# A change to a kernel

A Trainium2 kernel in raw Bass. Each change is traced through the code before it is run; then its result is given, and at the end why.

## The inputs

The reference program's inputs, by name, type and shape:

~~~text
L0_attn_hidden_states: float32 [8, 512, 128]
L0_attn_Wq: float32 [128, 128]
L0_attn_Wk: float32 [128, 128]
L0_attn_Wv: float32 [128, 128]
L0_attn_Wlr: float32 [32, 128]
L0_attn_Wg: float32 [128, 128]
L0_attn_Wo: float32 [128, 128]
L0_attn_cq: float32 [128, 4]
L0_attn_ck: float32 [128, 4]
L0_attn_cv: float32 [128, 4]
L0_attn_W_in_init: float32 [1, 4, 16, 8]
L0_attn_W_out_init: float32 [1, 4, 16, 8]
L0_attn_ln_g: float32 [8]
L0_attn_ln_b: float32 [8]
L0_ffn_W_router: float32 [8, 128]
L0_ffn_W_gate: float32 [8, 512, 128]
L0_ffn_W_up: float32 [8, 512, 128]
L0_ffn_W_down: float32 [8, 128, 512]
L1_attn_in_proj_w: float32 [128, 512]
L1_attn_conv_w: float32 [256, 1, 4]
L1_attn_conv_b: float32 [256]
L1_attn_x_proj_w: float32 [256, 96]
L1_attn_dt_proj_w: float32 [64, 256]
L1_attn_dt_proj_b: float32 [256]
L1_attn_A_log: float32 [256, 16]
L1_attn_D_param: float32 [256]
L1_attn_out_proj_w: float32 [256, 128]
L1_ffn_gate_w: float32 [128, 8]
L1_ffn_gate_b: float32 [8]
L1_ffn_w1: float32 [8, 128, 512]
L1_ffn_b1: float32 [8, 512]
L1_ffn_w2: float32 [8, 512, 128]
L1_ffn_b2: float32 [8, 128]
~~~

## The kernel

This version passes the check below. Parts that the changes do not touch are left out, as marked.

~~~python
from contextlib import ExitStack
import concourse.bass as bass
from concourse import mybir
F32 = mybir.dt.float32
BF16 = mybir.dt.bfloat16
I32 = mybir.dt.int32
U32 = mybir.dt.uint32
ALU = mybir.AluOpType
ACT = mybir.ActivationFunctionType
AX_X = mybir.AxisListType.X
P = 128
B, L, D = 8, 512, 128
T = B * L
NT = T // P
G4 = NT // 4
H, HD, DI, CH = 16, 8, 4, 16
NCH = L // CH
E = 8
# ... lines 19 to 22 left out
CAP = int(1.25 * T / E)
CT = CAP // P
DIN, NS, DTR = 256, 16, 64
XD = DTR + 2 * NS
GD = DIN // P
# ... lines 28 to 32 left out
PARTS = ((0, SPLIT), (SPLIT, L))
EPS = 1e-5
SKIP = 1 << 20
def bc(ap, axis, n):
    a = ap.unsqueeze(axis)
    shape = list(a.shape)
    shape[axis] = n
# ... lines 40 to 64 left out
    def wait(self, n=None):
# ... lines 66 to 68 left out
    def link(self, ins):
        self.mark(ins)
        self.wait()
# ... lines 72 to 78 left out
def build(nc, d):
    with ExitStack() as ctx:
# ... lines 81 to 91 left out
        slots_x1 = dram("slots_x1", [E * CAP, D])
        slots_y1 = dram("slots_y1", [E * CAP, D])
        bc_scr = dram("bc_scr", [2 * 2 * NS, L])
        ps = ctx.enter_context(nc.psum_tensor("ps", [P, 8, 512], F32))
# ... lines 96 to 102 left out
        xn = sb("xn", [P, NT, D])
# ... lines 104 to 107 left out
        wproj = sb("wproj", [P, 4 * P])
# ... lines 109 to 116 left out
        cv = sb("cv", [P, 4, L])
        gateT = sb("gateT", [P, T])
        K = sb("K", [P, HD, L])
        V = sb("V", [P, HD, L])
        Q = sb("Q", [P, HD, L])
        O = sb("O", [P, HD, L])
        nrm = sb("nrm", [P, 2, L])
        LR = sb("LR", [P, 2, L])
# ... lines 125 to 132 left out
        sl_put = sb("sl_put", [P, 2, NT], I32)
# ... lines 134 to 145 left out
        route = Dispatch(O[:]), Dispatch(Q[:])
# ... lines 147 to 152 left out
        r = Region(xn[:])
# ... lines 154 to 158 left out
        LZ = r.take(2, L)
# ... lines 160 to 168 left out
        oT = (wu_a[:, E * F - B * SPLIT:E * F].rearrange("p (b t) -> p b t", b=B),
              wd_a[:, E * F - B * (L - SPLIT):E * F].rearrange("p (b t) -> p b t", b=B))
        gate_bt = gateT[:].rearrange("p (b t) -> p b t", b=B)
        groups = [(k, half) for k in range(L // P) for half in range(2)]
# ... lines 173 to 183 left out
        X = sb("X", [P, 2 * DI * HD])
        r = Region(wproj[:])
        KK, VC = r.take(2 * CH, HD), r.take(CH, HD)
        WI, WO = sb("WI", [P, 2, DI * HD]), sb("WO", [P, 2, DI * HD])
        MK, MQ, ZK, ZQ = (sb(n, [P, CH]) for n in ("MK", "MQ", "ZK", "ZQ"))
        M2, M3, Z2, Z3 = (sb(n, [P, 2 * DI]) for n in ("M2", "M3", "Z2", "Z3"))
        GR = sb("GR", [P, 4, DI * HD])
        seg = sb("seg", [P, DI * HD, CH + 1])
        r = Region(wg_a[:])
        w_inp, w_x1, w_dt1, w_o1 = r.take(2 * DIN), r.take(GD, XD), r.take(DIN), r.take(GD, D)
        conv_b1, dt_b1, d_1 = r.take(GD), r.take(GD), r.take(GD)
        a_neg, w_rt1, b_rt1, b_e1, b_e2 = r.take(GD, NS), r.take(E), r.take(E), r.take(E, FC), r.take(E)
        w_e2_odd, xg1_odd = r.take(FC, D), r.take(CT, D)
        w_cv = r.take(CONV, DIN)
        cw_rows = wu_a[:, 0:CONV * DIN].rearrange("p (k d) -> p k d", k=CONV)
        r = Region(wu_a[:])
        w_e1_even, w_e1_odd, w_e2_even, hid1 = r.take(F), r.take(F), r.take(FC, D), r.take(FC, CAP)
        r = Region(wd_a[:])
        xg1_even, xgT1, yg1, dA_far = r.take(CT, D), r.take(CAP), r.take(CT, D), r.take(4, L)
        w_e1, w_e2, xg1 = (w_e1_even, w_e1_odd), (w_e2_even, w_e2_odd), (xg1_even, xg1_odd)
        even_odd = [Region(K[:]), Region(gateT[:])]
        h1, res1, del1, dh1 = ([r.take(GD, L) for r in even_odd] for _ in range(4))
        r = Region(V[:])
        xd1, dA_near, sp1 = r.take(L), r.take(4, L), r.take(GD, L)
        r = Region(Q[:])
        st_g1, yc_g0, yo_g1 = r.take(2, L), r.take(4, L), r.take(2, L)
        r = Region(nrm[:])
        ye_g1 = r.take(L)
        st_g0 = LR[:]
        d_diag = upper[:], GR[:].rearrange("p a b -> p (a b)")
        yo_g1 = yo_g1[:, 0, :], yo_g1[:, 1, :], flat(seg[:])[:, 0:L]
        b_rows = cv[:]
        c_first = O[:].rearrange("p e t -> p (e t)").rearrange("p (n t) -> p n t", t=L)
        c_later = xn[:].rearrange("p i c -> p (i c)").rearrange("p (n t) -> p n t", t=L)
        def c_rows(c):
            return c_later if c else c_first
        yT1 = xgT1
        y1_first = K[:].rearrange("p e t -> p (e t)").rearrange("p (i c) -> p i c", c=D)
        def dA(k):
            return (dA_near, dA_far)[k // 4 % 2][:, k % 4, :]
        s1 = O[:].rearrange("p e t -> p (e t)")
        x_loaded = sem("x_loaded")
        w_loaded = sem("w_loaded")
        we_loaded = sem("we_loaded")
        consts_ready = sem("consts_ready")
        pool_order = sem("pool_order")
        zeroed = sem("zeroed")
        dve_order = sem("dve_order")
        act_order = sem("act_order")
        ln_var = sem("ln_var")
        ln_std = sem("ln_std")
        xn_ready = sem("xn_ready")
        xnT_ps = sem("xnT_ps")
        xnT_copied = sem("xnT_copied")
        proj_ps = sem("proj_ps")
        gate_ps = sem("gate_ps")
        lr_ps = sem("lr_ps")
        tap_first = sem("tap_first")
        taps_ready = sem("taps_ready")
        conv_done = sem("conv_done")
        silu_done = sem("silu_done")
        gate_copied = sem("gate_copied")
        lr_copied = sem("lr_copied")
        stored = [sem(f"stored{i}") for i in range(4)]
        lr_stored = [sem(f"lr_stored{k}") for k in range(2)]
        heads_loaded = sem("heads_loaded")
        squared = sem("squared")
        norm2 = sem("norm2")
        norm_root = sem("norm_root")
        lr_in = sem("lr_in")
        lr_log = sem("lr_log")
        logits_ps = sem("logits_ps")
        logits_ready = sem("logits_ready")
        probs_ready = sem("probs_ready")
        mask_ready = sem("mask_ready")
        ranks_ps = sem("ranks_ps")
        slots_ready = sem("slots_ready")
# ... lines 261 to 307 left out
        scattered1 = sem("scattered1")
# ... lines 309 to 315 left out
        sp_ready = sem("sp_ready")
        delta_ready = sem("delta_ready")
        b_used = sem("b_used")
        dA_ready = sem("dA_ready")
        scanned = sem("scanned")
        yc_ready = sem("yc_ready")
        bc_stored = sem("bc_stored")
        b_loaded = [sem(f"b_loaded{k}") for k in range(2)]
        inject0 = sem("inject0")
        dh_made = sem("dh_made")
        c_loaded = [sem(f"c_loaded{k}") for k in range(2)]
        y_paired = sem("y_paired")
        diag_ready = sem("diag_ready")
        y0_used = sem("y0_used")
        y1_used = sem("y1_used")
        yt_ready = sem("yt_ready")
        s1_ps = sem("s1_ps")
        s1_copied = sem("s1_copied")
        e1_loaded = [sem(f"e1_loaded{k}") for k in range(2)]
        moe_ps = sem("moe_ps")
        moe_out = sem("moe_out")
        y1_stored = sem("y1_stored")
        y1_gathered = [sem(f"y1_gathered{g}") for g in range(G4)]
        y1_scaled = sem("y1_scaled")
        own_g0 = sem("own_g0")
        own_g1 = sem("own_g1")
        out_ready = sem("out_ready")
        sp_log = sem("sp_log")
        sp_abs = sem("sp_abs")
        sp_exp = sem("sp_exp")
        res_ready = sem("res_ready")
        dh_ready = sem("dh_ready")
# ... lines 348 to 353 stand in the diff
            if not (isinstance(v, int) and v <= 0):
                eng.wait_ge(s, v)
        LAST = B - 1
        LAST_ORDER = (0, 1, 4, 5, 6, 2, 3, 7)
        def own(c):
            return c in (0, LAST)
        def product(c, g, n):
            if n < 0:
                c, n = c - 1, n + NS
            if own(c):
                return (own_g0, own_g1)[g], (NS if c else 0) + n + 1
            return (yc_ready, yc_g1_ready)[g], (c - 1) * NS + n + 1
        UNITS = NS // 2 + 1
        def units(c):
            return NS if own(c) else UNITS
        def units_before(c):
            return NS + (c - 1) * UNITS if c else 0
        def unit_ready(c, u):
            if own(c):
                return product(c, 1, u)
            if u < UNITS - 2:
                return y_paired, (c - 1) * (UNITS - 2) + u + 1
            return product(c, 1, u + NS - UNITS)
# ... lines 377 to 384 stand in the diff
        def delta_bank(r, g):
            return 6 if r else 7 - g
        def pq_of(eng, c):
            return eng.tensor_tensor(PQ, bc(Q[:, :, bass.ds(c * CH, CH)], 2, DI),
                                     bc(WI[:, 1, :].rearrange("p (D e) -> p e D", D=DI), 3, CH), ALU.mult)
        def op_of(eng):
            return eng.tensor_tensor(OP, bc(EQ, 2, HD), CS.rearrange("p (D e) l -> p D e l", D=DI)[:, :, :, 1:CH + 1], ALU.mult)
        block = ctx.enter_context(nc.Block())
        @block.sync
        def _(sp):
            for g in range(4):
                sp.dma_start(x[:, 8 * g:8 * g + 8, :],
                             d["x"].rearrange("(i p) c -> p i c", p=P)[:, 8 * g:8 * g + 8, :]).then_inc(x_loaded, 16)
            for dst, src in ((wproj[:], "wproj"), (wlr[:], "wlr"), (wo[:], "wo"),
                             (taps[:].rearrange("p a b -> p (a b)"), "taps"), (ln_gb[:], "ln_gb"), (wrt[:], "wrt"),
                             (X[:], "state0")):
                sp.dma_start(dst, d[src]).then_inc(w_loaded, 16)
            for dst, src in ((wg_a, "wg_a"), (wu_a, "wu_a"), (wd_a, "wd_a")):
                sp.dma_start(dst[:], d[src]).then_inc(we_loaded, 16)
            def heads_load(b):
                for w, dst in ((1, K), (2, V), (0, Q)):
                    cu = 3 * b + w
                    sp.wait_ge(stored[cu % 4], 16 * (cu // 4 + 1))
                    sp.dma_start(dst[b * H:(b + 1) * H, :, :],
                                 qkv_scr[w].rearrange("(h e) (b t) -> b h e t", h=H, b=B)[b]).then_inc(heads_loaded, 16)
                sp.wait_ge(lr_stored[b % 2], 16 * (b // 2 + 1))
                sp.dma_start(LZ[b * H:(b + 1) * H, :, :],
                             lr_scr.rearrange("(h j) (b t) -> b h j t", h=H, b=B)[b]).then_inc(heads_loaded, 16)
            sp.wait_ge(xn_ready, NT)
            for cu in range(NCU):
                b, w = divmod(cu, 3)
                sp.wait_ge(silu_done, cu + 1)
                sp.dma_start(qkv_scr[w, :, b * L:(b + 1) * L], cv[:, cu % 4, :]).then_inc(stored[cu % 4], 16)
                if w == 0 and b >= 1:
                    sp.wait_ge(lr_copied, b)
                    sp.dma_start(lr_scr[:, (b - 1) * L:b * L], LR[0:2 * H, (b - 1) % 2, :]).then_inc(lr_stored[(b - 1) % 2], 16)
# ... lines 421 to 423 left out
            sp.dma_start(lr_scr[:, (B - 1) * L:B * L], LR[0:2 * H, (B - 1) % 2, :]).then_inc(lr_stored[(B - 1) % 2], 16)
# ... lines 425 to 432 left out
            with sp.Fori(1, ROUTED_STEPS - 1) as c:
                for k in range(TPS):
                    sp.wait_ge(xg_used, c * TPS + (k + 1))
                    sp.dma_start(xg[:, k, :], slots_x[bass.ds((c + 1) * (TPS * P) + k * P, P), :]).then_inc(xg_loaded[k], 16)
                    sp.wait_ge(y_copied, c * TPS + (k + 2 - TPS))
                    sp.dma_start(slots_y[bass.ds((c - 1) * (TPS * P) + k * P, P), :], yg[:, k, :]).then_inc(y_stored[k], 16)
# ... lines 439 to 448 left out
            def turn(n):
                lo, hi = PARTS[n]
                sp.wait_ge(o_ready, n + 1)
                sp.dma_start(o_scr[n].rearrange("p (e t) -> p e t", e=HD), O[:, :, lo:hi]).then_inc(o_stored, 16)
# ... lines 453 to 460 left out
            def expert_loads(e, k):
                sp.dma_start(w_e1[k], d["w_e1"][bass.ds(e * P, P), :]).then_inc(e1_loaded[k], 16)
                sp.dma_start(flat(w_e2[k]), d["w_e2"][:, bass.ds(e * FC * D, FC * D)]).then_inc(e1_loaded[k], 16)
                sp.dma_start(xg1[k], slots_x1[bass.ds(e * CAP, CAP), :].rearrange("(i p) c -> p i c", p=P)).then_inc(e1_loaded[k], 16)
            def expert_store(e):
                sp.wait_ge(moe_out, e * PIECES + PIECES)
                sp.dma_start(slots_y1[bass.ds(e * CAP, CAP), :].rearrange("(i p) c -> p i c", p=P), yg1).then_inc(y1_stored, 16)
            def bc_store(r):
                sp.wait_ge(xd_copied, r + 1)
                sp.dma_start(bc_scr[2 * NS * (r % 2):2 * NS * (r % 2 + 1), :], xd1[DTR:XD, :]).then_inc(bc_stored, 16)
            def b_load(c, q):
                if q == 0:
                    sp.wait_ge(bc_stored, 16 * (c + 1))
                since(sp, b_used, c * NS + 2 * q - 2)
                pair = bc_scr.rearrange("(q n) t -> q (n t)", n=2)
                at = NS * (c % 2) + q
                sp.dma_start(b_rows[:, 2 * (q % 2):2 * (q % 2) + 2, :].rearrange("p n t -> p (n t)"),
                             pair[at:at + 1, :].partition_broadcast(P).rearrange("p o t -> p (o t)")).then_inc(b_loaded[q % 2], 16)
            def c_load(c, q):
                if q == 0:
                    sp.wait_ge(bc_stored, 16 * (c + 1))
                if 4 * c + q >= 2:
                    sp.wait_ge(*product(c, 1, 4 * q - 5))
                four = bc_scr.rearrange("(q n) t -> q (n t)", n=4)
                at = NS // 2 * (c % 2) + NS // 4 + q
                sp.dma_start(c_rows(c)[:, 4 * (q % 2):4 * (q % 2) + 4, :].rearrange("p n t -> p (n t)"),
                             four[at:at + 1, :].partition_broadcast(P).rearrange("p o t -> p (o t)")).then_inc(c_loaded[q % 2], 16)
            def row(c):
                for n in range(NS):
                    if n % 2 == 0 and n < NS - 2:
                        b_load(c, n // 2 + 1)
                    if n == 1 and c:
# ... lines 493 to 507 stand in the diff
                    for q in (piece_units(c, n - 1) if n else piece_units(c - 1, NS - 1) if c else ()):
                        e, p = divmod(q, PIECES)
                        if p == PIECES - 1:
                            expert_store(e)
                            if e + 2 < E:
                                expert_loads(e + 2, e % 2)
            bc_store(0)
            b_load(0, 0)
            c_load(0, 0)
            c_load(0, 1)
            for c in range(B):
                row(c)
            for k, g in enumerate(LAST_ORDER):
                sp.wait_ge(out_ready, k + 1)
                sp.dma_start(d["out"].rearrange("(i p) c -> p i c", p=P)[:, 4 * g:4 * g + 4, :], x[:, 4 * g:4 * g + 4, :]).then_inc(out_stored, 16)
            sp.wait_ge(out_stored, 16 * G4)
        @block.gpsimd
        def _(pool):
            o = Order(pool, pool_order)
            o.mark(pool.memset(ident[:], 0.0))
            o.mark(pool.memset(ones[:], 1.0))
            o.mark(pool.memset(zero, 0.0))
            o.mark(pool.memset(first_of_e[:], 1.0))
            o.link(pool.memset(seg[:], 1.0))
            pool.affine_select(out=ident[:], in_=ident[:], compare_op=ALU.not_equal, fill=1.0, base=0,
                               pattern=[[-1, P]], channel_multiplier=1).then_inc(consts_ready, 1)
            pool.affine_select(out=upper[:], in_=ones[:], compare_op=ALU.is_ge, fill=0.0, base=0,
                               pattern=[[1, P]], channel_multiplier=-1).then_inc(consts_ready, 1)
            pool.iota(iota_e[:], [[1, E]], base=0, channel_multiplier=0,
                      allow_small_or_imprecise_dtypes=True).then_inc(consts_ready, 1)
            pool.iota(iota_t[:], [[1, TILES_A]], base=0, channel_multiplier=0,
                      allow_small_or_imprecise_dtypes=True).then_inc(consts_ready, 1)
# ... lines 540 to 544 left out
            for r in range(E * CAP // (4 * P)):
                pool.dma_start(slots_x1[r * 4 * P:(r + 1) * 4 * P, :].rearrange("(p i) c -> p (i c)", p=P),
                               zero).then_inc(zeroed, 16)
            pool.wait_ge(zeroed, ZEROED)
            pool.wait_ge(slots_ready, 1)
            pool.wait_ge(xn_ready, NT)
            def scatter(lo, hi):
                for i in range(lo, hi):
                    for j in range(2):
                        pool.indirect_dma_start(out=slots_x, out_offset=bass.IndirectOffsetOnAxis(ap=sl_put[:, j, i:i + 1], axis=0),
                                                in_=xn[:, i, :], in_offset=None).then_inc(scattered, 16)
            tiles_before = NT // 2 - 2
            scatter(0, tiles_before)
            for c in range(FIRST):
                pool.wait_ge(rec_k, c + 1)
                scatter(tiles_before + (NT - tiles_before) * c // FIRST, tiles_before + (NT - tiles_before) * (c + 1) // FIRST)
            def q_product(c):
                pool.wait_ge(p3_ready, c)
                pool.wait_ge(q_ps, c)
                pq_of(pool, c).then_inc(pq_ready, 1)
            def o_product(c):
                pool.wait_ge(qh_ready, c + 1)
                pool.wait_ge(o_ps, c + 1)
                op_of(pool).then_inc(op_ready, 1)
            q_product(FIRST)
            with pool.Fori(FIRST, AFTER - 1) as c:
                o_product(c)
                q_product(c + 1)
            o_product(AFTER - 1)
            q_product(AFTER)
            def gather(lo, hi):
                for i in range(lo, hi):
                    for j, dst in enumerate((xn[:], xnT[:].rearrange("p (i c) -> p i c", c=D))):
                        pool.indirect_dma_start(out=dst[:, i, :], out_offset=None, in_=slots_y,
                                                in_offset=bass.IndirectOffsetOnAxis(ap=sl_put[:, j, i:i + 1], axis=0)
                                                ).then_inc(y_gathered[i // 4], 16)
            for k in range(TPS):
                pool.wait_ge(y_stored[k], 16 * (ROUTED_STEPS + 1))
            beside = 5
            for c in range(AFTER, NCH - 1):
                gather(beside * (c - AFTER), beside * (c - AFTER) + 2)
                o_product(c)
                q_product(c + 1)
                gather(beside * (c - AFTER) + 2, beside * (c + 1 - AFTER))
# ... lines 589 to 607 stand in the diff
                        pool.wait_ge(c_loaded[n // 4 % 2], c * 32 + (n // 8 * 16 + 16))
                    cn = c_rows(c)[:, n % 8, :]
                    pool.wait_ge(scanned, c * (GD * NS) + (GD * n + 1))
                    pool.wait_ge(y0_used, c * NS + (n - 3))
                    pool.tensor_tensor(yc_g0[:, n % 4, :], st_g0[:, n % 2, :], cn, ALU.mult).then_inc(yc_ready, 1)
                    u = n // 2 if n < NS - 2 else n - NS + UNITS
                    whole = n % 2 or n >= NS - 2
                    y = yo_g1[(units_before(c) + u) % 3] if whole else ye_g1
                    pool.wait_ge(scanned, c * (GD * NS) + (GD * n + 2))
                    if whole:
                        pool.wait_ge(y1_used, units_before(c) + u - 2)
                    else:
                        since(pool, y_paired, (c - 1) * (UNITS - 2) + u)
                    pool.tensor_tensor(y, st_g1[:, n % 2, :], cn, ALU.mult).then_inc(yc_g1_ready, 1)
                    if n % 2 and n < NS - 2:
                        pool.wait_ge(*product(c, 1, n))
                        pool.tensor_tensor(y, y, ye_g1, ALU.add).then_inc(y_paired, 1)
                    if n in (10, 11):
# ... lines 626 to 635 stand in the diff
            pool.wait_ge(inp_ps, B * 2 * GD)
            pool.wait_ge(scanned, LAST * GD * NS)
            pool.wait_ge(y0_used, LAST * NS)
            pool.wait_ge(y1_used, units_before(LAST))
            for g in LAST_ORDER:
                if g == 2:
                    pool.wait_ge(s1_ps, LAST)
                for i in range(4 * g, 4 * g + 4):
                    for j, dst in enumerate((y1_first, xnT[:].rearrange("p (i c) -> p i c", c=D))):
                        pool.indirect_dma_start(out=dst[:, i, :], out_offset=None, in_=slots_y1,
                                                in_offset=bass.IndirectOffsetOnAxis(ap=sl_get[:, j, i:i + 1], axis=0)
                                                ).then_inc(y1_gathered[g], 16)
        @block.tensor
        def _(pe):
            pe.wait_ge(consts_ready, 6)
            def logits(layer, tiles, w):
                for i in tiles:
                    m = pe.matmul(ps[:, logit_bank[layer], i * E:(i + 1) * E], xnT[:, i * P:(i + 1) * P], w, start=True, stop=True)
                return m
            def ranks(layer):
                pe.wait_ge(mask_ready, layer + 1)
                mk = route[layer].mask.rearrange("p i e -> p (i e)")
                pe.matmul(ps[:, rank_bank[layer], 0:NT * E], upper[:], mk, start=True, stop=True).then_inc(ranks_ps, 1)
                pe.matmul(ps[:, logit_bank[layer], 0:NT * E], ones[:], mk, start=True, stop=True).then_inc(ranks_ps, 1)
            for g in range(G4):
                if g >= 2:
                    pe.wait_ge(xnT_copied, g - 1)
                for j in range(4):
                    i = 4 * g + j
                    pe.wait_ge(xn_ready, i + 1)
                    t = pe.transpose(ps[:, g % 2, j * P:(j + 1) * P], xn[:, i, :], ident[:])
                t.then_inc(xnT_ps, 1)
            pe.wait_ge(w_loaded, 16 * 7)
            for b in range(B):
                rhs = xnT[:, b * L:(b + 1) * L]
                pe.wait_ge(xnT_copied, b + 1)
                for w in range(3):
# ... lines 673 to 675 left out
                    pe.matmul(ps[:, 2 + cu % 4, :], wproj[:, w * P:(w + 1) * P], rhs, start=True, stop=True).then_inc(proj_ps, 1)
# ... lines 677 to 679 left out
                pe.matmul(ps[:, 6, :], wproj[:, 3 * P:4 * P], rhs, start=True, stop=True).then_inc(gate_ps, 1)
# ... lines 681 to 684 left out
            pe.wait_ge(slots_ready, 1)
# ... lines 686 to 690 left out
            def up(c, k):
                n0 = c * TPS - FIRST * TPS
                off = pe.value_load(texp_i[0:1, bass.ds(n0 + k, 1)], min_val=0, max_val=(E - 1) * F)
                pe.wait_ge(xgT_copied, n0 + (k + 1))
                pe.matmul(ps[:, 1 + 2 * k, :], xgT[:, k, :], wg_a[:, bass.ds(off, F)], start=True, stop=True).then_inc(gu_ps, 1)
                pe.matmul(ps[:, 2 + 2 * k, :], xgT[:, k, :], wu_a[:, bass.ds(off, F)], start=True, stop=True).then_inc(gu_ps, 1)
# ... lines 697 to 701 left out
            def down(c, k):
                n0 = c * TPS - FIRST * TPS
                off = pe.value_load(texp_i[0:1, bass.ds(n0 + k, 1)], min_val=0, max_val=(E - 1) * F)
                pe.wait_ge(hidT_copied, n0 + (k + 1))
                pe.wait_ge(y_copied, n0 + (k + 1))
                for f in range(FC):
                    m = pe.matmul(ps[:, 0, 0:D], hidT[:, k, f * P:(f + 1) * P],
                                  wd_a[:, bass.ds(off + f * D, D)], start=(f == 0), stop=(f == FC - 1))
# ... lines 710 to 755 left out
            def o_mean(n, bank):
                lo, hi = PARTS[n]
                pe.wait_ge(o_copied, hi // CH + 1)
                over_e(O[:, :, lo:hi], bank, hi - lo).then_inc(o_mean_ps, 1)
# ... lines 760 to 769 left out
            def turn(g):
                pe.wait_ge(xn_ready, NT + 4 * g + 4)
                pe.wait_ge(s_used, g + 1)
                for j, i in enumerate(group_tiles(g)):
                    t = pe.transpose(ps[:, group_bank[g], j * P:(j + 1) * P], xn[:, i, :], ident[:])
# ... lines 775 to 799 left out
            def piece(q):
# ... lines 801 to 809 left out
                elif p < 10:
                    f, half = divmod(p - 2, 2)
                    m = pe.matmul(bank[:, 0:CAP // 2], w_e1[k][:, f * P:(f + 1) * P],
                                  xgT1[:, half * (CAP // 2):(half + 1) * (CAP // 2)], start=True, stop=True)
                elif p < 12:
                    half = p - 10
                    for f in range(FC):
                        m = pe.matmul(bank[:, 0:CAP // 2], w_e2[k][:, f, :],
                                      hid1[:, f, half * (CAP // 2):(half + 1) * (CAP // 2)], start=(f == 0), stop=(f == FC - 1))
# ... lines 819 to 822 left out
            def inner(r, g):
                bank = ps[:, in_bank(r, g), :]
                if g < GD:
                    for sh in range(CONV):
                        m = pe.matmul(bank[:, sh:L], w_cv[:, CONV - 1 - sh, g * P:(g + 1) * P], xnT[:, r * L:(r + 1) * L - sh],
                                      start=(sh == 0), stop=(sh == CONV - 1))
                else:
                    m = pe.matmul(bank, w_inp[:, g * P:(g + 1) * P], xnT[:, r * L:(r + 1) * L], start=True, stop=True)
# ... lines 831 to 838 left out
            def sum_g0(c, n):
                if n == 0:
                    since(pe, s1_copied, c)
# ... lines 842 to 928 left out
        def _(act):
# ... lines 930 to 936 left out
            for g in range(G4):
                act.wait_ge(xnT_ps, g + 1)
                act.activation(xnT[:, g * 512:(g + 1) * 512], ps[:, g % 2, :], ACT.Copy).then_inc(xnT_copied, 1)
# ... lines 940 to 943 left out
            for cu in range(NCU):
# ... lines 945 to 948 left out
                act.activation(cv[:, cu % 4, :], ps[:, 2 + cu % 4, :], ACT.Copy, scale=taps[:, w, 3:4]).then_inc(tap_first, 1)
                if cu >= 1:
                    silu(cu - 1)
                if w == 2:
                    act.wait_ge(gate_ps, b + 1)
                    act.activation(gateT[:, b * L:(b + 1) * L], ps[:, 6, :], ACT.Copy).then_inc(gate_copied, 1)
# ... lines 955 to 957 left out
                    act.activation(LR[0:2 * H, b % 2, :], ps[0:2 * H, 7, :], ACT.Copy).then_inc(lr_copied, 1)
# ... lines 959 to 976 left out
            def xT(c, k):
                act.wait_ge(xg_used, c * TPS - (FIRST * TPS - k - 1))
                act.activation(xgT[:, k, :], ps[:, 0, 0:P], ACT.Copy).then_inc(xgT_copied, 1)
# ... lines 980 to 982 left out
            def hT(c, k):
                act.wait_ge(hidT_ps, c * TPS - (FIRST * TPS - k - 1))
                act.activation(hidT[:, k, :], ps[:, 1 + 2 * k, :], ACT.Copy).then_inc(hidT_copied, 1)
            def y(c, k):
                act.wait_ge(y_ps, c * TPS - (FIRST * TPS - k - 1))
                act.wait_ge(y_stored[k], c * 16 - (FIRST - 1) * 16)
                act.activation(yg[:, k, :], ps[:, 0, 0:D], ACT.Copy).then_inc(y_copied, 1)
            def o_copy(c):
                act.wait_ge(o_ps, c + 2)
                act.activation(O[:, :, bass.ds(c * CH, CH)], ps[:, 7, 0:HD * CH].rearrange("p (d l) -> p d l", d=HD), ACT.Copy).then_inc(o_copied, 1)
            def packed(a, c, n):
                return a[:, :, bass.ds(c * CH, n * CH)].rearrange("p e t -> p t e")
            def step(c, here, before=False, after=False, start=False, last=False, early=None, late=None):
# ... lines 996 to 1011 left out
                if not last:
                    act.activation(VC, packed(V, c, 1), ACT.Copy).then_inc(v_packed, 1)
                    act.activation(KK, packed(K, c, 2), ACT.Copy).then_inc(k_packed, 1)
# ... lines 1015 to 1023 left out
                if not last:
# ... lines 1025 to 1030 left out
                if not last:
                    act.activation(VV.rearrange("p j (e l) -> p e j l", e=HD),
                                   V[:, :, bass.ds(c * CH, 2 * CH)].rearrange("p e (j l) -> p e j l", j=2), ACT.Copy).then_inc(v_pair, 1)
# ... lines 1034 to 1049 left out
            def o_square(n):
                lo, hi = PARTS[n]
                act.wait_ge(o_centred, n + 1)
                act.activation(o_sq[:, :, 0:hi - lo], O[:, :, lo:hi], ACT.Square).then_inc(o_squared, 1)
# ... lines 1054 to 1066 left out
            def decay_rates():
                act.wait_ge(w1_loaded, 16 * N_W1)
                o.link(act.activation(a_neg, a_neg, ACT.Exp))
                o.link(act.activation(a_neg, a_neg, ACT.Copy, scale=-1.0))
# ... lines 1071 to 1074 left out
            step(NCH - 1, False, last=True)
            o_copy(NCH - 1)
            def mix_silus(gs):
                for g in gs:
                    act.wait_ge(mix_ready, g + 1)
                    v = xn[:, 4 * g:4 * g + 4, :]
# ... lines 1081 to 1085 left out
            def xnT_copy(g):
                k, half = groups[g]
                act.wait_ge(xnT_ps, G4 + g + 1)
                act.activation(xnT[:].rearrange("p (b k t) -> p k b t", b=B, k=4)[:, k, 4 * half:4 * half + 4, :],
                               ps[:, group_bank[g], :].rearrange("p (b t) -> p b t", b=4), ACT.Copy).then_inc(xnT_copied, 1)
# ... lines 1091 to 1115 left out
            def piece(q):
# ... lines 1117 to 1119 left out
                if p < 2:
                    w = min(4, CT - 4 * p) * P
                    i = act.activation(xgT1[:, 4 * p * P:4 * p * P + w], bank[:, 0:w], ACT.Copy)
                elif p < 10:
                    f, half = divmod(p - 2, 2)
                    i = act.activation(hid1[:, f, half * (CAP // 2):(half + 1) * (CAP // 2)], bank[:, 0:CAP // 2], ACT.Relu,
                                       bias=b_e1[:, e, f:f + 1])
                elif p < 12:
                    half = p - 10
                    i = act.activation(yT1[:, half * (CAP // 2):(half + 1) * (CAP // 2)], bank[:, 0:CAP // 2], ACT.Identity,
                                       bias=b_e2[:, e:e + 1])
                else:
# ... lines 1132 to 1134 left out
                    i = act.activation(yg1[:, 4 * (p - 12):4 * (p - 12) + w, :], bank[:, 0:w * D].rearrange("p (i c) -> p i c", c=D), ACT.Copy)
# ... lines 1136 to 1148 left out
            def xd_copy(r, s):
                act.wait_ge(xd_ps, r + 1)
                since(act, bc_stored, 16 * r)
                act.activation(xd1[0:XD, :], ps[0:XD, 6, :], ACT.Copy).then_inc(xd_copied, 1)
# ... lines 1153 to 1157 left out
                for g in range(GD):
                    act.wait_ge(sp_abs, r * GD + (g + 1))
                    act.activation(sp1[:, g, :], sp1[:, g, :], ACT.Exp, scale=-1.0).then_inc(sp_exp, 1)
            def softplus_log(r, s):
                for g in range(GD):
                    act.wait_ge(sp_exp, r * GD + (g + 1))
                    act.activation(sp1[:, g, :], sp1[:, g, :], ACT.Ln, bias=1.0).then_inc(sp_log, 1)
            def decays(c, s, n):
                if n == 0:
                    act.wait_ge(delta_ready, c * GD + GD)
                for g in range(GD):
                    k = GD * n + g
                    since(act, scanned, c * (GD * NS) + (k - 7))
                    act.activation(dA(k), del1[s][:, g, :], ACT.Exp, scale=a_neg[:, g, n:n + 1]).then_inc(dA_ready, 1)
            def row(c, s):
                t = 1 - s
                r, r2 = c + 1, c + 2
                for n in range(NS):
                    if n + 2 < NS:
                        decays(c, s, n + 2)
                    elif c < LAST:
                        decays(r, t, n + 2 - NS)
                    if n == 4 and c:
                        s1_copy(c - 1)
                    if r < B:
                        if n == 4:
                            silus(r, t)
                        if n == 6:
                            xd_copy(r, t)
                        if n == 8:
                            softplus_parts(r, t, 0)
                        if n == 9:
# ... lines 1190 to 1202 stand in the diff
                act.activation(ps[:, 2 + g, :], dh1[s][:, g, :], ACT.Copy).then_inc(dh_ready, 1)
            def s1_copy(c):
                act.wait_ge(s1_ps, c + 1)
                act.activation(s1[:, bass.ds(c * L, L)], ps[:, 4, :], ACT.Copy).then_inc(s1_copied, 1)
            for g in range(GD):
                taps1(0, 0, g)
            silus(0, 0)
            xd_copy(0, 0)
            for g in range(GD):
                softplus_parts(0, 0, g)
            softplus_exp(0, 0)
            softplus_log(0, 0)
            decays(0, 0, 0)
            for g in range(GD):
                dh_copy(0, 0, g)
            for g in range(GD):
                taps1(1, 1, g)
            decays(0, 0, 1)
            for c in range(B):
                row(c, c % 2)
            def scale(g):
                act.wait_ge(y1_gathered[g], 16 * 8)
                for j, dst in enumerate((y1_first, xnT[:].rearrange("p (i c) -> p i c", c=D))):
                    for i in range(4 * g, 4 * g + 4):
                        a = act.activation(dst[:, i, :], dst[:, i, :], ACT.Copy, scale=w12[:, j, i:i + 1])
                a.then_inc(y1_scaled, 1)
            for g in LAST_ORDER[:2]:
                scale(g)
            s1_copy(B - 1)
            for k, g in enumerate(LAST_ORDER):
                if k + 2 < G4:
                    scale(LAST_ORDER[k + 2])
                act.wait_ge(mix_ready, G4 + k + 1)
                v = flat(y1_first)[:, g * 512:(g + 1) * 512]
                act.activation(v, v, ACT.Silu).then_inc(mix_silu, 1)
        @block.vector
        def _(dve):
            o = Order(dve, dve_order)
            tt = dve.tensor_tensor
            def layernorm():
# ... lines 1243 to 1251 left out
                for i in range(NT):
                    dve.tensor_scalar(xn[:, i, :], x[:, i, :], mv[:, i, 0:1], rstd[:, i:i + 1], ALU.subtract, ALU.mult).then_inc(xn_ready, 1)
            def dispatch(layer):
# ... lines 1255 to 1302 left out
                else:
                    o.link(dve.tensor_scalar(keep, rank, float(CAP), None, ALU.is_le))
                    o.link(dve.tensor_scalar(tl[:, 2, :], iota_e[:], float(CAP), -1.0, ALU.mult, ALU.add))
# ... lines 1306 to 1310 left out
                if layer == 0:
                    dve.tensor_copy(sl_put[:], slot[:]).then_inc(slots_ready, 1)
# ... lines 1313 to 1322 left out
                dve.tensor_copy(sl_put[:], slot[:]).then_inc(slots_ready, 1)
# ... lines 1324 to 1327 left out
            for cu in range(NCU):
                w, s = cu % 3, cu % 4
                dve.wait_ge(tap_first, cu + 1)
                for sh in (1, 2, 3):
                    i = dve.scalar_tensor_tensor(cv[:, s, sh:L], ps[:, 2 + s, 0:L - sh], taps[:, w, 3 - sh:4 - sh],
                                                 cv[:, s, sh:L], ALU.mult, ALU.add)
# ... lines 1334 to 1358 left out
            def keys_of(c):
                return K[:, :, bass.ds(c * CH, CH)]
# ... lines 1361 to 1376 left out
            def step(c, routed, first=False, last=False, alone=False, early=None, late=None):
                ts = bass.ds(c * CH, CH)
                kc, vc = K[:, :, ts], V[:, :, ts]
                lr_of = lambda j, c: LR[:, j, bass.ds(c * CH, 1)]
# ... lines 1381 to 1441 left out
                if last:
# ... lines 1443 to 1502 left out
            def o_centre(n):
                lo, hi = PARTS[n]
                dve.wait_ge(o_mean_ps, n + 1)
                dve.scalar_tensor_tensor(O[:, :, lo:hi], bc(ps[:, (1, 0)[n], 0:hi - lo], 1, HD), -1.0 / HD, O[:, :, lo:hi],
# ... lines 1507 to 1511 left out
            def o_scale(n):
# ... lines 1513 to 1515 left out
                tt(O[:, :, lo:hi], O[:, :, lo:hi], bc(nrm[:, 0, lo:hi], 1, HD), ALU.mult).then_inc(o_ready, 1)
# ... lines 1517 to 1525 left out
            step(NCH - 1, False, last=True)
            o.wait()
            def combine(g):
                a, b2 = xn[:, 4 * g:4 * g + 4, :], xnT[:].rearrange("p (i c) -> p i c", c=D)[:, 4 * g:4 * g + 4, :]
# ... lines 1530 to 1533 left out
            def add_group(g):
                v, xs = by_group(xn[:], g), by_group(x[:], g)
# ... lines 1536 to 1549 left out
            def group_norm(g):
# ... lines 1551 to 1553 left out
                for i in group_tiles(g):
                    dve.tensor_scalar(xn[:, i, :], x[:, i, :], mv[:, i, 0:1], rstd[:, i:i + 1], ALU.subtract, ALU.mult).then_inc(xn_ready, 1)
# ... lines 1556 to 1596 left out
            def delta_sum(r, s, g):
                dve.wait_ge(sp_log, r * GD + (g + 1))
                tt(del1[s][:, g, :], del1[s][:, g, :], sp1[:, g, :], ALU.add).then_inc(delta_ready, 1)
            def delta_h(r, s, g):
                dve.wait_ge(delta_ready, r * GD + (g + 1))
                tt(dh1[s][:, g, :], del1[s][:, g, :], h1[s][:, g, :], ALU.mult).then_inc(dh_made, 1)
# ... lines 1603 to 1626 left out
                    since(dve, y0_used, c * NS + (n - 3))
                    tt(yc_g0[:, n % 4, :], st(n, 0), cn, ALU.mult).then_inc(own_g0, 1)
                    since(dve, y1_used, units_before(c) + n - 2)
                    tt(yo_g1[(units_before(c) + n) % 3], st(n, 1), cn, ALU.mult).then_inc(own_g1, 1)
                for n in range(NS):
                    inject(n, 0)
                    inject(n, 1)
                    if own(c) and n:
                        own_products(n - 1)
                    scan(n, 0)
                    scan(n, 1)
                    if n == 1 and c:
                        finish(c - 1, t)
                if own(c):
                    own_products(NS - 1)
            for g in range(GD):
                dve.tensor_scalar(d_diag[g], ident[:], d_1[:, g:g + 1], None, ALU.mult).then_inc(diag_ready, 1)
            for g in range(GD):
                delta_sum(0, 0, g)
            for g in range(GD):
                delta_h(0, 0, g)
            for c in range(B):
                row(c, c % 2)
            finish(B - 1, 1)
            dve.wait_ge(s1_copied, B)
            last = None
            for k, g in enumerate((*LAST_ORDER, None)):
                if g is not None:
                    y1, y2 = (flat(a)[:, g * 512:(g + 1) * 512] for a in (y1_first, xnT[:]))
                    dve.wait_ge(y1_scaled, k + 1)
                    tt(y1, y1, y2, ALU.add).then_inc(mix_ready, 1)
                if last is not None:
                    v = flat(y1_first)[:, last * 512:(last + 1) * 512]
                    xs = x[:, 4 * last:4 * last + 4, :].rearrange("p i c -> p (i c)")
                    dve.wait_ge(mix_silu, G4 + k)
                    o.link(tt(v, v, s1[:, last * 512:(last + 1) * 512], ALU.mult))
                    tt(xs, xs, v, ALU.add).then_inc(out_ready, 1)
                last = g
def host(inputs):
    import numpy as np
    c = np.ascontiguousarray
    a = {k: np.asarray(v) for k, v in inputs.items()}
    r = {}
    r["x"] = c(a["L0_attn_hidden_states"].reshape(T, D))
    r["wproj"] = c(np.concatenate([a[f"L0_attn_W{n}"].T for n in "qkvg"], axis=1))
    r["wlr"] = c(a["L0_attn_Wlr"].T)
    r["wo"] = c(a["L0_attn_Wo"].T)
    r["taps"] = c(np.concatenate([a["L0_attn_cq"], a["L0_attn_ck"], a["L0_attn_cv"]], axis=1))
    r["ln_gb"] = c(np.stack([np.tile(a["L0_attn_ln_g"], H), np.tile(a["L0_attn_ln_b"], H)], axis=1))
    st = np.concatenate([a[n][0].transpose(1, 0, 2).reshape(H, DI * HD) for n in ("L0_attn_W_in_init", "L0_attn_W_out_init")], axis=1)
    r["state0"] = c(np.tile(st, (B, 1)))
    r["wrt"] = c(a["L0_ffn_W_router"].T)
    r["wg_a"] = c(a["L0_ffn_W_gate"].transpose(2, 0, 1).reshape(D, E * F))
    r["wu_a"] = c(a["L0_ffn_W_up"].transpose(2, 0, 1).reshape(D, E * F))
    r["wd_a"] = c(a["L0_ffn_W_down"].reshape(E, D, FC, P).transpose(3, 0, 2, 1).reshape(P, E * FC * D))
    r["w_in1"] = c(a["L1_attn_in_proj_w"])
    rows = lambda m: c(m.reshape(GD, P, -1).transpose(1, 0, 2).reshape(P, -1))
    for n, k in (("w_x1", "x_proj_w"), ("w_o1", "out_proj_w"), ("conv_b1", "conv_b"),
                 ("dt_b1", "dt_proj_b"), ("d_1", "D_param"), ("a_log", "A_log")):
        r[n] = rows(a["L1_attn_" + k])
    r["conv_rows"] = c(a["L1_attn_conv_w"].reshape(DIN, CONV).T.reshape(1, CONV * DIN))
    r["w_dt1"] = c(a["L1_attn_dt_proj_w"])
    r["w_rt1"] = c(a["L1_ffn_gate_w"])
    r["b_rt1"] = c(a["L1_ffn_gate_b"].reshape(1, E))
    r["b_e1"] = c(a["L1_ffn_b1"].reshape(E, FC, P).transpose(2, 0, 1).reshape(P, E * FC))
    r["b_e2"] = c(a["L1_ffn_b2"].T)
    r["w_e1"] = c(a["L1_ffn_w1"].reshape(E * D, F))
    r["w_e2"] = c(a["L1_ffn_w2"].reshape(E, FC, P, D).transpose(2, 0, 1, 3).reshape(P, E * FC * D))
    return r
def kernel(**inputs):
    import numpy as _np
# ... lines 1698 to 1707 left out
    return _np.asarray(got).reshape(B, L, D)
~~~

## The check

Each version is built for the chip and then run in the instruction-level simulator with its race detector on. The run must end, and the outputs must be finite and agree with the reference within bounds. A version can fail by a data race, a semaphore race, a deadlock, NaN or inf, wrong values, a read of memory that it has not written, or a refusal by the build. The simulator fills memory that was never written with NaN and refuses most reads of bytes that still belong to an earlier tile.

## Change 1, to the kernel above

~~~diff
--- before.py
+++ after.py
@@ -348,6 +348,7 @@
         yc_g1_ready = sem("yc_g1_ready")
         N_W1 = 13
         PIECES = 14
+        ROW1_START = 6
         NCU = 3 * B
         ZEROED = 16 * (TILES_A // 4 + E * CAP // (4 * P))
         def since(eng, s, v):
@@ -377,8 +378,10 @@
         def piece_units(c, n):
             if own(c):
                 return ()
-            twice = (2, 11, 13) if c <= 4 else (11, 13)
-            q = (c - 1) * 19 - max(c - 5, 0) + n + sum(m < n for m in twice)
+            if c == 1:
+                return (n - ROW1_START,) if n >= ROW1_START else ()
+            twice = (2, 6, 9, 10, 11) if c <= 3 else (2, 6, 9, 11)
+            q = NS - ROW1_START + (c - 2) * 20 + min(c - 2, 2) + n + sum(m < n for m in twice)
             return (q, q + 1) if n in twice else (q,)
         def in_bank(r, g):
             return (6, 7, 7, 6)[g] if r == 0 else 7 if (r, g) == (1, 1) else 6
@@ -493,15 +496,15 @@
                         c_load(c, 1)
                     if n == 5:
                         c_load(c, 2)
+                    if n == 4 and c == 1:
+                        sp.wait_ge(scattered1, 16 * 2 * NT)
+                        for k in range(2):
+                            expert_loads(k, k)
                     if n == 7 and c < LAST:
                         bc_store(c + 1)
                     if n == 9:
                         c_load(c, 3)
                     if n == 13 and c < LAST:
-                        if c == 0:
-                            sp.wait_ge(scattered1, 16 * 2 * NT)
-                            for k in range(2):
-                                expert_loads(k, k)
                         c_load(c + 1, 0)
                     if n == 14 and c < LAST:
                         b_load(c + 1, 0)
@@ -589,19 +592,24 @@
             gather(beside * (NCH - 1 - AFTER), NT)
             for g in range(G4):
                 pool.wait_ge(y_gathered[g], 16 * 8)
-            pool.wait_ge(slots_ready, 2)
-            pool.wait_ge(xn_ready, 2 * NT)
-            for i in range(NT):
-                for j in range(2):
-                    pool.indirect_dma_start(out=slots_x1, out_offset=bass.IndirectOffsetOnAxis(ap=sl_put[:, j, i:i + 1], axis=0),
-                                            in_=xn[:, i, :], in_offset=None, bounds_check=E * CAP - 1,
-                                            oob_is_err=False).then_inc(scattered1, 16)
             def delta_sum(r, s, g):
                 pool.wait_ge(sp_log, r * GD + (g + 1))
                 pool.tensor_tensor(del1[s][:, g, :], del1[s][:, g, :], sp1[:, g, :], ALU.add).then_inc(delta_ready, 1)
             def delta_h(r, s, g):
                 pool.wait_ge(delta_ready, r * GD + (g + 1))
                 pool.tensor_tensor(dh1[s][:, g, :], del1[s][:, g, :], h1[s][:, g, :], ALU.mult).then_inc(dh_made, 1)
+            pool.wait_ge(slots_ready, 2)
+            pool.wait_ge(xn_ready, 2 * NT)
+            for i in range(NT):
+                if i == 3 * NT // 4:
+                    for g in range(GD):
+                        delta_sum(1, 1, g)
+                    for g in range(GD):
+                        delta_h(1, 1, g)
+                for j in range(2):
+                    pool.indirect_dma_start(out=slots_x1, out_offset=bass.IndirectOffsetOnAxis(ap=sl_put[:, j, i:i + 1], axis=0),
+                                            in_=xn[:, i, :], in_offset=None, bounds_check=E * CAP - 1,
+                                            oob_is_err=False).then_inc(scattered1, 16)
             def row(c, s):
                 for n in range(NS):
                     if n % 4 == 0:
@@ -626,10 +634,6 @@
                         delta_sum(c + 1, 1 - s, n - 10)
                     if n in (12, 13):
                         delta_h(c + 1, 1 - s, n - 12)
-            for g in range(GD):
-                delta_sum(1, 1, g)
-            for g in range(GD):
-                delta_h(1, 1, g)
             for c in range(1, LAST):
                 row(c, c % 2)
             pool.wait_ge(y1_stored, 16 * (E + 1))
@@ -1190,13 +1194,13 @@
                             softplus_parts(r, t, 1)
                             softplus_exp(r, t)
                             softplus_log(r, t)
+                    if c < LAST and n == NS - 1:
+                        for g in range(GD):
+                            dh_copy(r, t, g)
                     if r2 < B and n in (13, 15):
                         taps1(r2, s, n // 15)
                     for q in piece_units(c, n):
                         piece(q)
-                if c < LAST:
-                    for g in range(GD):
-                        dh_copy(r, t, g)
             def dh_copy(r, s, g):
                 act.wait_ge(dh_made, r * GD + (g + 1))
                 since(act, (inject0, b_used)[g], r * NS)
~~~

### Trace

1. The hunks, in order.
   - `ROW1_START = 6`: a new constant.
   - `piece_units`: a new map from (row, n) to expert piece numbers. It is used by sp and ACT, and the PE use is not printed.
   - sp `row`: the `scattered1` wait and the first two `expert_loads` move from row 0, n == 13 (before `c_load(c + 1, 0)`) to row 1, n == 4.
   - Pool: `delta_sum`/`delta_h` are defined earlier. Their (1, 1) calls move inside the scatter loop at i == 24. The scatters read `xn[:, i, :]`, write `slots_x1` and raise `scattered1`.
   - Pool: the old (1, 1) calls after `row` are removed.
   - ACT `row`: `dh_copy(r, t, g)` moves ahead of `taps1` and the pieces of n == 15.

2. `piece_units`: does it still cover every unit once? There are E * PIECES = 8 * 14 = 112 units.
   - Row 1: n = 6..15 gives q = 0..9.
   - Row 2: the base is 16 - 6 + 0 + 0 = 10. Five values are doubled, so 21 units, 10..30. At n = 2, q = 12 and 13; at n = 3, q = 10 + 3 + 1 = 14.
   - Row 3: base 10 + 20 + 1 = 31, 21 units, 31..51.
   - Row 4: base 10 + 40 + 2 = 52, 20 units, 52..71.
   - Row 5: base 10 + 60 + 2 = 72, units 72..91.
   - Row 6: base 10 + 80 + 2 = 92, units 92..111.
   
   Unit 111 is the last piece of e = 7, and sp stores it in row 7 at n = 0 through `piece_units(c - 1, NS - 1)`. The partition is exact.

3. The moved expert loads: are they early enough for unit 0? sp issues them at n == 4 of row 1, while ACT takes unit 0 at n == 6 of row 1. The destinations are `w_e1`, `w_e2` and `xg1`, each loaded later than before, so their earlier readers only gain time. `slots_x1` is read by `xg1` loads behind `sp.wait_ge(scattered1, 16 * 2 * NT)` = 1024, which is all 64 DMAs. That read of DRAM stays ordered.

4. Can the new place of that wait deadlock? sp stops at row 1, n == 4 until Pool has issued all scatters. Pool stops at i == 24 on `sp_log` >= 3 and 4, which ACT raises in row 0 at n = 9. ACT's printed needs there include `xd_copied` work with `bc_stored` 16, posted by `bc_store(0)` before any row. sp meanwhile runs through row 0 without waiting on Pool. Row 0 products are DVE's (`own(0)`), so DVE does not need Pool either. No cycle appears in the printed lines.

5. The removed block at row 0, n == 13: what else did its wait protect? The old order on sp was `sp.wait_ge(scattered1, 16 * 2 * NT)`, then `expert_loads`, then `c_load(c + 1, 0)`. The wait therefore preceded `c_load(1, 0)` as well. That load writes `c_rows(c)[:, 4 * (q % 2):4 * (q % 2) + 4, :]`, and `c_rows(1)` is `c_later`, a view of `xn[:]`.

   `xn` is [P, 32, 128], 4096 columns, seen as 8 rows of 512. With q = 0 the load writes rows 0..3, columns 0..2047, which are tiles i = 0..15 of `xn`. The scatters read `in_=xn[:, i, :]` for i = 0..31. The same bytes are the source of 32 scatter DMAs.

6. Is `c_load(1, 0)` still ordered after those scatters by something else? Its waits, with c = 1 and q = 0, are:
   - `sp.wait_ge(bc_stored, 16 * (c + 1))` = 32. This comes from `bc_store(1)` at row 0, n == 7, behind `xd_copied` >= 2, an ACT copy of PE output.
   - `4 * c + q` = 4 >= 2, so `product(1, 1, -5)`. n < 0 gives c = 0, n = 11, hence `own_g1` >= 12. DVE raises it after its own product of state 11 in row 0.
   - Earlier on the sp queue: `b_load(0, 7)` at n = 12 with `b_used` >= 12, also row 0 progress.
   
   None of these counts a scatter. The row 0 deltas come from `delta_sum(0, 0, g)` and `delta_h(0, 0, g)` on DVE, and ACT's `dh_copy(0, 0, g)` follows them, so Pool does not feed row 0.

7. Could Pool's (1, 1) deltas give the order? They raise `dh_made` after 48 scatters (i = 0..23, two each) have been issued. ACT consumes that in `dh_copy(1, ...)` at n == 15 of row 0, which `own_g1` >= 12 does not require. Even where the order is consumed, it is only issue order. The Trainium skill's page on DMA bandwidth and descriptors states that the ordering an author has is the completion semaphore, and that issuing through the same engine or queue is no substitute. Only `scattered1` reports that the reads of `xn` are finished, and no printed line waits on it before this load.

8. The second half of `xn`: `c_load(1, 1)` at row 1, n == 1 writes rows 4..7, tiles 16..31. Its waits are `product(1, 1, -1)` = `own_g1` >= 16 and nothing on `scattered1`. sp reaches the moved wait only at n == 4, after this load. Tiles 24..31 are scattered after Pool's pause at i == 24, which makes the window wider. `c_load(1, 2)` at n == 5 does come after the wait.

9. Timing: does row 0 take long enough to hide this? Pool may start the 64 scatters once `slots_ready` 2 and `xn_ready` 64 are up, and no semaphore ties row 0's pace to them. A late scatter would read C rows in place of activations into `slots_x1`, so wrong values would follow, but the unordered pair stands on every schedule.

10. ACT's `dh_copy` move: does it run before its inputs? It waits `dh_made` >= r * GD + g + 1 and `inject0`/`b_used` through `since`, unchanged. At n = 15 in row 0, `decays(r, t, 1)` has already been issued above it, and ACT's last row 0 decays were issued at n = 13, so `inject0` = 16 can be reached. For this row, the printed lines close the suspicion of a stall.

11. Pool's (1, 1) deltas inside the loop: the operands are `del1[1]`, `sp1`, `dh1[1]` and `h1[1]`, all SBUF tiles, legal for GpSimd. The waits on `sp_log` and `delta_ready` go with them. `del1` and its kin lie in `K` and `gateT`, not in `xn`. No fault is added there.

12. Weighing: the piece schedule, the expert loads and the delta move hold. The certain fault is that `c_load(1, 0)` and `c_load(1, 1)` overwrite `xn` while the `slots_x1` scatters may still be reading it, with no semaphore between. The left-out lines could order it only through an unseen wait on `scattered1`, and none is printed ahead of these loads. The forecast is a data race in SBUF on `xn`, reported before any value comparison.

Verdict before the run: it fails with a data race (chance of passing: 4 in 100).

### Result

The version failed with a data race.

~~~text
RaceCondition: Single-core race (core 0)
WRITE(xn) without proper synchronization with prior op READ(xn) that updates scattered1 to 32, but this WRITE only waited on scattered1 >= 0. Both are SDMA packets (numbered per (queue, engine) ring, over the whole run, in the order their producers registered them): prior is packets on SWDGE queue 0 (qPoolDynamic) engines 0,1,2,3,4,5,6,7,8,9,10,11,12,13,14,15 (#157 on engine 0); current is packets on HWDGE queue of SP (qSPDynamicHW) engines 0,1,2,3,4,5,6,7,8,9,10,11,12,13,14,15 (#257 on engine 0): different DMA queues, and nothing but a waited semaphore orders packets across queues. Remedy: wa [cut]
Prior Instruction I-1098 :  PL DMACopy out=[dt.float32@slots_x1_set:[[128, 5120], [1, 128]]] in=[dt.float32@xn_set:[[4096, 128], [1, 128]], dt.int32@sl_put_set+32:[[64, 128], [1, 1]], R[Pool_val_5119_1096]] queue=qPoolDynamic mode=Copy oob_is_err=False cce_op=AluOpType.bypass single_packet=False ant_dge_precooked=False  update:S[scattered1]+=16
Current Instruction I-342 :  SP DMACopy wait:S[own_g1]>=12 out=[dt.float32@xn_set:[[4096, 128], [1, 2048]]] in=[dt.float32@bc_scr_set+24576:[[0, 128], [1, 2048]]] queue=qSPDynamicHW mode=Copy oob_is_err=True cce_op=AluOpType.bypass single_packet=False ant_dge_precooked=True  update:S[c_loaded0]+=16
~~~

## Trying a fix

Steps 5 and 6 found this: I-342 is `c_load(1, 0)`, waiting `own_g1` >= 12 and writing 2048 columns of `xn`; I-1098 is tile 0's second scatter, raising `scattered1` to 32. All 1024 must precede that load; waiting before it also covers step 8's `c_load(1, 1)`.

~~~diff
--- before.py
+++ after.py
@@ -498,5 +498,4 @@
                         c_load(c, 2)
                     if n == 4 and c == 1:
-                        sp.wait_ge(scattered1, 16 * 2 * NT)
                         for k in range(2):
                             expert_loads(k, k)
@@ -506,4 +505,6 @@
                         c_load(c, 3)
                     if n == 13 and c < LAST:
+                        if c == 0:
+                            sp.wait_ge(scattered1, 16 * 2 * NT)
                         c_load(c + 1, 0)
                     if n == 14 and c < LAST:
~~~

The full count now stands before both writes of `xn`, and the later expert loads inherit it in queue order. The new risk is a cycle through Pool's pause at tile 24, but ACT raises `sp_log` at n == 9, and sp has already issued `bc_store(1)` and every row 0 load before it waits. A second fault in the new piece schedule or the moved `dh_copy`, whose PE side is not printed, remains the main doubt. Chance of passing: 87 in 100.

The patched version passed the check.

The pass confirms that waiting for the full count before `c_load(1, 0)` cures the reported race and brings no deadlock in the simulator; the patched version was not run on a chip. No run tested `c_load(1, 1)` alone. The forecast's "both writes of `xn`" is too few: `c_load(1, 2)`, `c_load(1, 3)` and later rows write it too. The later place of the wait, and sp's freedom to run ahead into row 1, are given up.

## Why change 1 failed

The deciding rule is in the Trainium skill's page on DMA bandwidth and descriptors: the ordering an author has is the completion semaphore; and, as the message puts it, nothing but a waited semaphore orders packets across queues. Before the change, the wait beside the first expert loads stood ahead of `c_load(c + 1, 0)` on sp, so it also guarded the alias `c_later` of `xn`. A chip is exposed too; actual corruption was not run.

The trace in hindsight. The forecast was right, by the real cause, and steps 5 and 6 decided it.

Step 9 is false in "no semaphore ties row 0's pace to them": `dh_copy(1, 1, g)` at ACT's row 0, n == 15 waits for `dh_made` 3 and 4, which Pool raises only after issuing 48 scatters. Step 7 had named that wait, and the race stands regardless, since issue is not completion. ACT's `decays(1, 1, 0)` at row 0, n == 14 is tied earlier still, by `delta_ready` 4, so step 6's "Pool does not feed row 0" holds only for row 0's own data.

The failing run settles `c_load(1, 0)`. The `c_load(1, 1)` overlap of step 8 is not named by it and follows from the printed waits, likely unless a left-out line orders it; the patched version orders both loads. Steps 4 and 10 rested on left-out lines that raise `b_used` and `inject0`, so step 10's "the printed lines close the suspicion of a stall" claimed too much. The patched version ended its run with the moved `dh_copy` and the new piece schedule in place, so neither stalled it.

To carry over. When a semaphore wait is moved later on an issuing queue, check every instruction it used to precede, not only the loads it was written for, for accesses that conflict with the source or the destination of the DMAs it counts, aliases included.
